# A change to a kernel

A Trainium2 kernel in raw Bass. Each change is traced through the code before it is run; then its result is given, and at the end why.

## The inputs

From the reference program:

~~~python
kernel_name = 'mk_cond_resid_d4_seqx_r2_4bebe5'
~~~

The reference program's inputs, by name, type and shape:

~~~text
x: float32 [32, 128, 2048]
cond_128: float32 [32, 128]
fside_S_0: float32 [128]
L0_cond_W0: float32 [128, 128]
L0_cond_b0: float32 [128]
L0_cond_W1: float32 [128, 128]
L0_cond_b1: float32 [128]
L0_cond_W2: float32 [128, 8]
L0_cond_b2: float32 [8]
L0_cond_weight: float32 [8, 128, 128, 1]
L0_cond_bias_k: float32 [8, 128]
L1_cond_weight: float32 [128, 32, 9]
L1_cond_c_weight: float32 [128, 128]
L2_cond_W0: float32 [128, 128]
L2_cond_b0: float32 [128]
L2_cond_W1: float32 [128, 128]
L2_cond_b1: float32 [128]
L2_cond_W2: float32 [128, 8]
L2_cond_b2: float32 [8]
L2_cond_weight: float32 [8, 128, 128, 1]
L2_cond_bias_k: float32 [8, 128]
L3_cond_W0: float32 [128, 128]
L3_cond_b0: float32 [128]
L3_cond_W1: float32 [128, 128]
L3_cond_b1: float32 [128]
L3_cond_W2: float32 [128, 8]
L3_cond_b2: float32 [8]
L3_cond_weight: float32 [8, 128, 128, 1]
L3_cond_bias_k: float32 [8, 128]
~~~

## The kernel

This version passes the check below. Parts that the changes do not touch are left out, as marked.

~~~python
import itertools
from contextlib import ExitStack
import concourse.bass as bass
from concourse import mybir
F32 = mybir.dt.float32
F32R = mybir.dt.float32r
ALU = mybir.AluOpType
ACT = mybir.ActivationFunctionType
AX_X = mybir.AxisListType.X
P = 128
B = 32
L = 2048
K = 8
PH = 4
G = 4
CG = P // G
T = L // PH
TAPS = 9
SHIFTS = 3
TAPMATS = SHIFTS * PH
NL = 3
OG = 16
NOG = P // OG
HO = OG // 2
HALF_ROWS = P // 2
ROUND = 2
ROUNDS = NOG // ROUND
MIXES = NL * ROUNDS
DMA = 16
PAIR = 2
QUAD = 4
HALVES = 2
PER = PH // HALVES
YBUFS = 4
CONV_A = 18
LAG = 3
LAST_WAIT = 5
# ... lines 38 to 41 left out
N_ONES = N_B2 + K
NB = NL * B
NET_COLS = N_ONES + NB
def half_rows(h):
    return slice(HALF_ROWS * h, HALF_ROWS * (h + 1))
def rows(g):
    return slice(CG * g, CG * (g + 1))
def wait(eng, semaphore, value):
    if value > 0:
        eng.wait_ge(semaphore, value)
def cond_resid_kernel(nc, x, net, consts, mix, bias, conv, c_weight, w3, out):
    with ExitStack() as ctx:
        def sb(name, shape, dt=F32):
            return ctx.enter_context(nc.sbuf_tensor(name, shape, dt))
        def sem(name):
            return ctx.enter_context(nc.semaphore(name))
        def two(name, shape, dt=F32):
            return [sb(f"{name}{j}", shape, dt) for j in range(2)]
        x_sb = two("x_sb", [P, G, T])
        x_hi = two("x_hi", [P, PER, T], F32R)
# ... lines 62 to 71 left out
        a0_rep = sb("a0_rep", [P, 2, G, PAIR, P])
# ... lines 73 to 81 left out
        eye_sb, diagonal_sb = consts_sb[:, 0:P], consts_sb[:, P:P + OG]
        mask_sb = consts_sb[:, P + OG:P + OG + HO]
        fside_sb, eye32_sb = consts_sb[:, P + OG + HO:P + OG + HO + G], consts_sb[:, P + OG + HO + G:]
        a0_dram = nc.dram_tensor("a0_pairs", [B // PAIR, P, PAIR * P], F32).ap()
        m_dram = nc.dram_tensor("m_pairs", [B // PAIR, P, PAIR * P], F32).ap()
        conv_f = sb("conv_f", [P, TAPMATS, P])
        cw_sb = sb("cw_sb", [P, G, P])
        bias_sb = sb("bias_sb", [K, NL, P])
        att3_sb = sb("att3_sb", [P, B])
        hid0 = sb("hid0", [P, NL, B])
        hid1 = sb("hid1", [P, NL, B])
        lmax = sb("lmax", [NB, 1])
        lsub = sb("lsub", [NB, K])
        lexp = sb("lexp", [NB, K])
        lsum = sb("lsum", [NB, 1])
        linv = sb("linv", [NB, 1])
        exps = sb("exps", [NB, 2, K, HO])
        inverses = sb("inverses", [NB, NB])
        att_hi = sb("att_hi", [P, NL, B], F32R)
        att_t = sb("att_t", [K, NL, B])
        c2_att = sb("c2_att", [P, NOG, B])
        def by_og(flat, at):
            return flat[:, at:at + NOG * P].rearrange("p (g m) -> p g m", g=NOG)
        m_flat = m_all[:].rearrange("p n m -> p (n m)")
        mix_f = [by_og(m_flat, NOG * P * n) for n in range(NL)]
        mix_diagonal = [m_flat[:, NOG * P * n:NOG * P * n + NOG * (P + OG)].rearrange(
            "p (g m) -> p g m", g=NOG)[:, :, 0:OG] for n in range(NL)]
        bias2_rows = by_og(a0_rep[:].rearrange("p s g k m -> p (s g k m)"), NOG * P)[0:K]
        rep_flat = m_rep[:].rearrange("p s g k m -> p (s g k m)")
        net_sb = rep_flat[:, 0:NET_COLS]
        w3_sb = by_og(rep_flat, NOG * P)
        x2_flat = [[b[:].rearrange("p g t -> p (g t)") for b in pair] for pair in (x2_hi, x2_lo)]
        mix_parts = [[by_og(x2_flat[half][n // 2], NOG * P * (n % 2)) for half in range(2)] for n in range(NL)]
        def by_batch(flat, at):
            return flat[:, at:at + B * HO].rearrange("p (b o) -> p b o", b=B)
        spread = [[by_batch(b[:].rearrange("p j m -> p (j m)"), 0) for b in (conv_hi, conv_lo)]]
        spread += [[by_batch(x2_flat[half][1], NOG * P + B * HO * n) for half in range(2)] for n in range(NL - 1)]
# ... lines 119 to 125 left out
        def banks(name, n):
            return ctx.enter_context(nc.psum_tensor(name, [P, n, T], F32))
        cv_ps = banks("cv_ps", G)
        aux_ps = banks("aux_ps", G)
        net_loaded = sem("net_loaded")
        net2_loaded = sem("net2_loaded")
        consts_loaded = sem("consts_loaded")
        mix_loaded = [sem(f"mix_loaded{n}") for n in range(NL)]
        bias_loaded = sem("bias_loaded")
        conv_loaded = sem("conv_loaded")
        e_loaded = sem("e_loaded")
        x_loaded = [sem(f"x_loaded{j}") for j in range(2)]
        x_first = [sem(f"x_first{j}") for j in range(2)]
        a0_rep_loaded = [sem(f"a0_rep_loaded{j}") for j in range(2)]
        m_rep_loaded = [sem(f"m_rep_loaded{j}") for j in range(2)]
        stored = [sem(f"stored{j}") for j in range(YBUFS)]
# ... lines 142 to 149 left out
        exp_done = sem("exp_done")
        exps_ready = sem("exps_ready")
        linv_made = sem("linv_made")
        inverses_made = sem("inverses_made")
        att_made = sem("att_made")
        att_split = sem("att_split")
        att3_ready = sem("att3_ready")
        att_t_made = sem("att_t_made")
        att_t_ready = sem("att_t_ready")
        spread_hi = [sem(f"spread_hi{n}") for n in range(NL)]
        spread_lo = [sem(f"spread_lo{n}") for n in range(NL)]
        mix_split = [sem(f"mix_split{n}") for n in range(NL)]
        mix_made = sem("mix_made")
        mix_eyed = [sem(f"mix_eyed{n}") for n in range(NL)]
        mix_out_v = sem("mix_out_v")
        mix_out_a = sem("mix_out_a")
        c_made = sem("c_made")
        bias_out = sem("bias_out")
        c2_att_ready = sem("c2_att_ready")
        e_made = sem("e_made")
# ... lines 170 to 176 left out
        x_hi_done = sem("x_hi_done")
        x_lo_done = sem("x_lo_done")
        l0_done = sem("l0_done")
# ... lines 180 to 188 left out
        RING = len(prep_ps)
        MIX_RING = 3
        def mix_bank(n, half):
            return (*prep_ps, aux_ps[:, 2, :], aux_ps[:, 3, :])[2 * (n % MIX_RING) + half]
        def mix_columns(n, half):
            layer, j = n // ROUNDS, ROUND * OG * (n % ROUNDS)
            to = a0_all if layer == 0 else a23_all[layer - 1]
            return to[:, :, j:j + ROUND * OG].rearrange("p b (g h o) -> p h g b o", g=ROUND, h=2)[:, half]
        h_ps = [[cv_ps[:, h, 0:B]] + [aux_ps[:, 2 * h + n, 0:B] for n in range(NL - 1)] for h in range(2)]
        logits_ps = cv_ps[:, 2, 0:K]
        d_ps = aux_ps[:, 1, 128:128 + G * B].rearrange("p (g n) -> p g n", g=G)
        c2_ps = aux_ps[:, 3, 256:256 + NOG * B].rearrange("p (g n) -> p g n", g=NOG)
        c0_ps = aux_ps[:, 1, 256:256 + B]
        att_ps = aux_ps[:, 0, 0:NB].rearrange("p (n b) -> p n b", b=B)
        att_lo_ps = aux_ps[:, 0, 128:128 + NB].rearrange("p (n b) -> p n b", b=B)
        att_t_ps = aux_ps[0:K, 1, 0:NB].rearrange("k (n b) -> k n b", b=B)
        QUAD_RING = RING - 1
        e_ps = prep_ps[QUAD_RING][:, 0:B]
        block = ctx.enter_context(nc.Block())
        @block.sync
        def _(sp):
            def load_half(n, h):
                sp.dma_start(x_sb[n % 2][:, PER * h:PER * (h + 1)],
                             x[n, :, PER * h:PER * (h + 1), :]).then_inc(x_first[h], DMA)
            def load(n):
                wait(sp, x_lo_done, HALVES * (n - 1))
                sp.dma_start(x_sb[n % 2][:], x[n]).then_inc(x_loaded[n % 2], DMA)
            def save(src, scratch, first, last, saved):
                sp.dma_start(scratch[first:last].rearrange("q p x -> p q x"),
                             src[:, PAIR * first:PAIR * last, :].rearrange("p (q n) m -> p q (n m)",
                                                                           n=PAIR)).then_inc(saved, DMA)
            def replicate(scratch, dst, loaded, pair, phases):
                for p in phases:
                    sp.dma_start(dst[rows(p), pair % 2].rearrange("c g n m -> c g (n m)"),
                                 scratch[pair].rearrange("(g c) x -> c g x", g=G)).then_inc(loaded[pair % 2], DMA)
            def replicate_a0(pair, phases):
                if pair < B // PAIR:
                    sp.wait_ge(a0_saved[min(pair, 1)], DMA)
                    wait(sp, a0_split, 2 * PAIR * (pair - 1))
                    replicate(a0_dram, a0_rep, a0_rep_loaded, pair, phases)
            def replicate_m(pair, phases):
                if pair < B // PAIR:
                    sp.wait_ge(m_saved[min(PAIR * pair // QUAD, 1)], DMA)
                    wait(sp, m_split, 2 * PAIR * (pair - 1))
                    replicate(m_dram, m_rep, m_rep_loaded, pair, phases)
            def store_last(p):
                k = HALVES * (B - 1) + p // PER
                if p % 2 == 0:
                    sp.wait_ge(y_out, PH * (B - 1) + p // 2 + 1)
                else:
                    sp.wait_ge(last_out, p // 2 + 1)
                sp.dma_start(out[B - 1, :, p, :], y_all[:, k % YBUFS, p % PER]).then_inc(stored[k % YBUFS], DMA)
            def store(n, h):
                k = HALVES * n + h
                sp.wait_ge(y_out, PH * n + PER * (h + 1))
                sp.dma_start(out[n, :, PER * h:PER * (h + 1), :], y_all[:, k % YBUFS]).then_inc(stored[k % YBUFS], DMA)
            sp.dma_start(net_sb[:, :N_W1], net[:, :N_W1]).then_inc(net_loaded, DMA)
            sp.dma_start(net_sb[:, N_W1:], net[:, N_W1:]).then_inc(net2_loaded, DMA)
            sp.dma_start(mix_f[0], mix[:, 0]).then_inc(mix_loaded[0], DMA)
            sp.dma_start(consts_sb[:], consts).then_inc(consts_loaded, DMA)
            for n in range(1, NL):
                sp.dma_start(mix_f[n], mix[:, n]).then_inc(mix_loaded[n], DMA)
            sp.dma_start(cw_sb[:], c_weight).then_inc(bias_loaded, DMA)
            sp.dma_start(bias_sb[:], bias[:, :NL * P].rearrange("k (n m) -> k n m", n=NL)).then_inc(bias_loaded, DMA)
            load_half(0, 0)
            load_half(0, 1)
            sp.dma_start(conv_f[:], conv).then_inc(conv_loaded, DMA)
            sp.dma_start(bias2_rows, bias[:, NL * P:].rearrange("k (g m) -> k g m", g=NOG)).then_inc(e_loaded, DMA)
            sp.dma_start(w3_sb, w3).then_inc(e_loaded, DMA)
            load(1)
            sp.wait_ge(mix_out_v, ROUNDS)
            sp.wait_ge(mix_out_a, ROUNDS)
            save(a0_all, a0_dram, 0, 1, a0_saved[0])
            replicate_a0(0, range(PH))
            save(a0_all, a0_dram, 1, B // PAIR, a0_saved[1])
            load(2)
            sp.wait_ge(c_made, 1)
            replicate_a0(1, range(PH))
            sp.wait_ge(m_out, 1)
            save(m_all, m_dram, 0, QUAD // PAIR, m_saved[0])
            sp.wait_ge(e_made, 1)
            sp.wait_ge(bias_out, 2)
            replicate_m(0, range(PH))
            load(3)
            sp.wait_ge(m_out, B // QUAD)
            save(m_all, m_dram, QUAD // PAIR, B // PAIR, m_saved[1])
            for n in range(B):
# ... lines 276 to 289 left out
        def _(pe):
            def hidden(layer, n):
                pe.wait_ge(net2_loaded if layer else net_loaded, DMA)
                if layer:
                    pe.wait_ge(gelus[0], n + 1)
                w, a = (w1_sb[:, n, :], hid0[:, n, :]) if layer else (w0_sb[:, n, :], cond_sb)
                pe.matmul(h_ps[layer][n], w, a, start=True, stop=True).then_inc(h_made[layer], 1)
            def logits():
                pe.matmul(logits_ps[0:NB], ones_sb, b2_sb, start=True, stop=False, skip_group_check=True)
                for n in range(NL):
                    pe.wait_ge(gelus[1], n + 1)
                    mm = pe.matmul(logits_ps[rows(n)], hid1[:, n, :], w2_sb[:, n, :], start=False, stop=True,
                                   skip_group_check=True)
                mm.then_inc(logits_made, 1)
            def attention():
                pe.wait_ge(exps_ready, 1)
                pe.wait_ge(inverses_made, 1)
                pe.matmul(att_ps.rearrange("p n b -> p (n b)"), exps[:].rearrange("q h k o -> q (h k o)"),
                          inverses[:], start=True, stop=True).then_inc(att_made, 1)
                pe.matmul(att_t_ps.rearrange("k n b -> k (n b)"), lexp[:], inverses[:], start=True,
                          stop=True).then_inc(att_t_made, 1)
            def warm(n):
                for _ in range(n):
                    pe.matmul(prep_ps[RING - 1][:, 0:P], w0_sb[:, 0, :], w0_sb[:, 1, :], start=True, stop=True)
            def bias_d():
                pe.wait_ge(bias_loaded, 2 * DMA)
                pe.wait_ge(att_t_ready, 1)
                for g in range(G):
                    pe.matmul(d_ps[:, g, :], cw_sb[:, g, :], cond_sb, start=True, stop=True)
            def mixture(n):
                layer, j = n // ROUNDS, n % ROUNDS
                wait(pe, mix_out_v, n + 1 - MIX_RING)
                wait(pe, mix_out_a, n + 1 - MIX_RING)
                (w_hi, w_lo), (a_hi, a_lo) = mix_parts[layer], spread[layer]
                for k, (w, a) in enumerate(((w_hi, a_hi), (w_lo, a_hi), (w_hi, a_lo))):
                    if j == 0:
                        pe.wait_ge(mix_split[layer], min(k, 1) + 1)
                        pe.wait_ge((spread_hi, spread_lo)[k // 2][layer], 1)
                    for i in range(ROUND):
                        for h in range(2):
                            mm = pe.matmul(mix_bank(n, h)[:, B * HO * i:B * HO * (i + 1)],
                                           w[half_rows(h), ROUND * j + i, :],
                                           a[half_rows(h)].rearrange("p b o -> p (b o)"), start=(k == 0 and i == 0),
                                           stop=(k == 2), skip_group_check=True)
                mm.then_inc(mix_made, 1)
            def quad_product(m):
                if m == 0:
                    pe.wait_ge(mix_out_v, MIXES)
                    pe.wait_ge(mix_out_a, MIXES)
                wait(pe, m_out, m + 1 - QUAD_RING)
                for k in range(QUAD):
                    n = QUAD * m + k
                    mm = pe.matmul(prep_ps[m % QUAD_RING][:, P * k:P * (k + 1)], a23_all[0][:, n, :],
                                   a23_all[1][:, n, :], start=True, stop=True)
                mm.then_inc(m_made, 1)
            def bias_0():
                pe.matmul(c0_ps, bias_sb[:, 0, :], att_t[:, 0, :], start=True, stop=True)
            def bias_2(groups):
                pe.wait_ge(e_loaded, 2 * DMA)
                for g in groups:
                    mm = pe.matmul(c2_ps[:, g, :], bias2_rows[:, g, :], att_t[:, 1, :], start=True, stop=True)
                return mm
            def bias_e(groups):
                if 0 in groups:
                    pe.wait_ge(c2_att_ready, 1)
                    for n in range(1, NL):
                        pe.matmul(e_ps, bias_sb[:, n, :], att_t[:, n, :], start=(n == 1), stop=False)
                for g in groups:
                    mm = pe.matmul(e_ps, w3_sb[:, g, :], c2_att[:, g, :], start=False, stop=(g == NOG - 1))
                return mm
            def layer0_steps(n, p):
                if n == 0 and p == 0:
                    pe.wait_ge(spread_lo[NL - 1], 1)
                    pe.wait_ge(att_t_ready, 1)
                    pe.wait_ge(c2_att_ready, 1)
                    pe.wait_ge(bias_out, 2)
                pe.wait_ge(a0_split, 2 * (n + 1))
                wait(pe, y_out, PH * (n - 3) + p + 1)
                i, steps = 0, 3 * G
                for g in range(G):
                    h = g // PER
                    if g % PER == 0:
                        pe.wait_ge(x_lo_done, HALVES * n + h + 1)
                    for w, a in ((a0_hi, x_hi), (a0_lo, x_hi), (a0_hi, x_lo)):
                        mm = pe.matmul(aux_ps[:, p, :], w[n % 2][rows(p), g, :], a[h][rows(p), g % PER, :],
                                       start=(i == 0), stop=(i == steps - 1))
                        i += 1
                        if i == steps:
                            mm.then_inc(l0_done, 1)
                        yield
# ... lines 380 to 397 left out
            def out_bank(n, p):
                return (cv_ps if n == B - 1 else aux_ps)[:, p, :]
# ... lines 400 to 415 left out
            def lane(g):
                for _ in range(LAG * g):
                    yield
                for n in range(B - 1):
                    yield from layer0_steps(n + 1, g)
                    conv = conv_steps(n, g)
                    if 0 < n < B - 2:
                        yield from itertools.islice(conv, CONV_A)
                        yield from out_steps(n - 1, g)
                    yield from conv
                yield from out_steps(B - 3, g)
                yield from conv_steps(B - 1, g)
                yield from out_steps(B - 2, g)
                for _ in range(LAST_WAIT - LAG * g):
                    yield
                yield from out_steps(B - 1, g)
            def in_turn(quads):
                while sum([next(q, True) is None for q in quads]):
                    pass
            for n in range(NL):
                hidden(0, n)
            for n in range(NL):
                hidden(1, n)
            logits()
            warm(4)
            attention()
            for n in range(MIXES):
                mixture(n)
            bias_d()
            bias_0()
            quad_product(0)
            bias_2(range(0, 4))
            quad_product(1)
            bias_2(range(4, NOG)).then_inc(c_made, 1)
            quad_product(2)
            quad_product(3)
            in_turn([layer0_steps(0, p) for p in range(PH)])
            quad_product(4)
            bias_e(range(0, 4))
            quad_product(5)
            bias_e(range(4, NOG)).then_inc(e_made, 1)
            quad_product(6)
            quad_product(7)
            in_turn([lane(g) for g in range(G)])
        @block.scalar
        def _(act):
            def gelu(layer, n):
                bias, to = ((b0_sb, hid0), (b1_sb, hid1))[layer]
                act.wait_ge(h_made[layer], n + 1)
                nc.scalar.activation(to[:, n, :], h_ps[layer][n], ACT.Gelu, bias=bias[:, n:n + 1]).then_inc(gelus[layer], 1)
            def mix_evacuate(n):
                act.wait_ge(mix_made, n + 1)
                nc.scalar.activation(mix_columns(n, 1),
                                     mix_bank(n, 1).rearrange("p (g b o) -> p g b o", g=ROUND, b=B),
                                     ACT.Identity).then_inc(mix_out_a, 1)
            for layer in range(2):
                for n in range(NL):
                    gelu(layer, n)
            act.wait_ge(logits_less_max, 1)
            nc.scalar.activation(lexp[:], lsub[:], ACT.Exp).then_inc(exp_done, 1)
            act.wait_ge(exp_done, 1)
            nc.scalar.activation(exps[:], lexp[:].unsqueeze(1).unsqueeze(3).to_broadcast([NB, 2, K, HO]),
                                 ACT.Identity).then_inc(exps_ready, 1)
            act.wait_ge(consts_loaded, DMA)
            act.wait_ge(linv_made, 1)
            nc.scalar.activation(inverses[:], eye_sb[0:NB, 0:NB], ACT.Identity,
                                 scale=linv[:]).then_inc(inverses_made, 1)
            def split_x_hi(h):
                act.wait_ge(x_first[h], DMA)
                nc.scalar.activation(x_hi[h][:], x_sb[0][:, PER * h:PER * (h + 1)], ACT.Identity).then_inc(x_hi_done, 1)
            def split_mix_hi(n):
                act.wait_ge(mix_eyed[n], 1)
                nc.scalar.activation(mix_parts[n][0], mix_f[n], ACT.Identity).then_inc(mix_split[n], 1)
            def x1_out(n):
                for p in range(PH):
                    act.wait_ge(l0_done, PH * n + p + 1)
                    nc.scalar.activation(x1_hi[n % 2][:, p, 1:T + 1], aux_ps[:, p, :], ACT.Identity,
                                         bias=c0_all[:, n:n + 1]).then_inc(x1_hi_done, 1)
            def x2_out(n):
                for g in range(G):
                    act.wait_ge(conv_done, PH * n + g + 1)
                    nc.scalar.activation(x2_hi[n % 2][:, g, :], cv_ps[:, g, :], ACT.Identity,
                                         bias=d_all[:, n, g:g + 1]).then_inc(x2_hi_done, 1)
            def evacuate_y(n, phases=range(PH)):
                for p in phases:
                    k = HALVES * n + p // PER
                    if p % PER == 0:
                        wait(act, stored[k % YBUFS], DMA * (k // YBUFS))
                    act.wait_ge(y_done, PH * n + p + 1)
                    bank = cv_ps if n == B - 1 else aux_ps
                    nc.scalar.activation(y_all[:, k % YBUFS, p % PER, :], bank[:, p, :], ACT.Identity,
                                         bias=e_all[:, n:n + 1]).then_inc(y_out, 1)
            def m_evacuate(m):
                act.wait_ge(m_made, m + 1)
                nc.scalar.activation(m_all[:, QUAD * m:QUAD * (m + 1), :].rearrange("p n m -> p (n m)"),
                                     prep_ps[m % QUAD_RING], ACT.Identity).then_inc(m_out, 1)
            split_mix_hi(1)
            split_mix_hi(2)
            for n in range(MIXES):
                mix_evacuate(n)
            split_x_hi(0)
            split_x_hi(1)
            for m in range(4):
                m_evacuate(m)
            act.wait_ge(bias_out, 2)
            x1_out(0)
            for m in range(4, B // QUAD):
                m_evacuate(m)
            for n in range(B):
                if 0 < n:
                    x2_out(n - 1)
                if n + 1 < B:
                    x1_out(n + 1)
                if n == 1:
                    act.wait_ge(e_out, 1)
                if 0 < n < B - 2:
                    evacuate_y(n - 1)
            evacuate_y(B - 3)
            x2_out(B - 1)
            evacuate_y(B - 2)
            evacuate_y(B - 1, range(0, PH, 2))
        @block.gpsimd
        def _(pool):
            for j in range(2):
                for buf in (x1_hi[j], x1_lo[j]):
                    nc.gpsimd.memset(buf[:, :, 0:T + 2:T + 1].bitcast(F32), 0.0).then_inc(zero_cols, 1)
            def add_identity(n):
                pool.wait_ge(mix_loaded[n], DMA)
                nc.gpsimd.tensor_tensor(mix_diagonal[n], mix_diagonal[n],
                                        diagonal_sb.unsqueeze(1).to_broadcast([P, NOG, OG]),
                                        ALU.add).then_inc(mix_eyed[n], 1)
            def split_mix_lo(n):
                pool.wait_ge(mix_eyed[n], 1)
                pool.wait_ge(mix_split[n], 1)
                nc.gpsimd.tensor_tensor(mix_parts[n][1], mix_f[n], mix_parts[n][0].bitcast(F32),
                                        ALU.subtract).then_inc(mix_split[n], 1)
            def split_a0(n):
                pair = n // PAIR
                src = a0_rep[:, pair % 2, :, n % PAIR, :]
                pool.wait_ge(a0_rep_loaded[pair % 2], DMA * PH * (pair // 2 + 1))
                wait(pool, l0_done, PH * (n - 1))
                nc.gpsimd.tensor_copy(a0_hi[n % 2][:], src).then_inc(a0_split, 1)
                pool.wait_ge(a0_split, 2 * n + 1)
                nc.gpsimd.tensor_tensor(a0_lo[n % 2][:], src, a0_hi[n % 2][:].bitcast(F32),
                                        ALU.subtract).then_inc(a0_split, 1)
            def split_m(n):
                pair = n // PAIR
                src = m_rep[:, pair % 2, :, n % PAIR, :]
                pool.wait_ge(m_rep_loaded[pair % 2], DMA * PH * (pair // 2 + 1))
                wait(pool, y_done, PH * (n - 1))
                nc.gpsimd.tensor_copy(m_hi[n % 2][:], src).then_inc(m_split, 1)
                pool.wait_ge(m_split, 2 * n + 1)
                nc.gpsimd.tensor_tensor(m_lo[n % 2][:], src, m_hi[n % 2][:].bitcast(F32),
                                        ALU.subtract).then_inc(m_split, 1)
            pool.wait_ge(consts_loaded, DMA)
            add_identity(0)
            add_identity(1)
            split_mix_lo(0)
            add_identity(2)
            split_mix_lo(1)
            split_mix_lo(2)
            pool.wait_ge(conv_loaded, DMA)
            for q in range(PH):
                centre = conv_f[:, PH + q, rows(q)]
                nc.gpsimd.tensor_tensor(centre, centre, eye32_sb, ALU.add).then_inc(pool_chain, 1)
            pool.wait_ge(pool_chain, PH)
            pool.wait_ge(mix_made, ROUNDS)
            nc.gpsimd.tensor_copy(conv_hi[:], conv_f[:]).then_inc(conv_split, 1)
            pool.wait_ge(conv_split, 1)
            nc.gpsimd.tensor_tensor(conv_lo[:], conv_f[:], conv_hi[:].bitcast(F32), ALU.subtract).then_inc(conv_split, 1)
            split_a0(0)
            split_a0(1)
            for n in range(B):
                if n + 2 < B:
                    split_a0(n + 2)
                split_m(n)
        @block.vector
        def _(dve):
            steps = [0]
            def after(ins):
                steps[0] += 1
                ins.then_inc(chain, 1)
                dve.wait_ge(chain, steps[0])
            def mix_evacuate(n):
                dve.wait_ge(mix_made, n + 1)
                nc.vector.tensor_copy(mix_columns(n, 0),
                                      mix_bank(n, 0).rearrange("p (g b o) -> p g b o", g=ROUND,
                                                               b=B)).then_inc(mix_out_v, 1)
            def split_x_lo(n, h):
                dve.wait_ge(x_hi_done, HALVES * n + h + 1)
                nc.vector.tensor_tensor(x_lo[h][:], x_sb[n % 2][:, PER * h:PER * (h + 1)], x_hi[h][:].bitcast(F32),
                                        ALU.subtract).then_inc(x_lo_done, 1)
            def split_x(n, h):
                dve.wait_ge(x_loaded[n % 2], DMA * ((n + 1) // 2 if n % 2 else n // 2))
                wait(dve, l0_done, PH * n)
                nc.vector.tensor_copy(x_hi[h][:], x_sb[n % 2][:, PER * h:PER * (h + 1)]).then_inc(x_hi_done, 1)
                split_x_lo(n, h)
            def x1_out(n):
                for p in range(PH):
                    dve.wait_ge(x1_hi_done, PH * n + p + 1)
                    nc.vector.scalar_tensor_tensor(x1_lo[n % 2][:, p, 1:T + 1], aux_ps[:, p, :], c0_all[:, n:n + 1],
                                                   x1_hi[n % 2][:, p, 1:T + 1].bitcast(F32), ALU.add,
                                                   ALU.subtract).then_inc(x1_lo_done, 1)
            def x2_out(n):
                for g in range(G):
                    dve.wait_ge(x2_hi_done, PH * n + g + 1)
                    nc.vector.scalar_tensor_tensor(x2_lo[n % 2][:, g, :], cv_ps[:, g, :], d_all[:, n, g:g + 1],
                                                   x2_hi[n % 2][:, g, :].bitcast(F32), ALU.add,
                                                   ALU.subtract).then_inc(x2_lo_done, 1)
            def spread_part(layer, half):
                src = (att_ps, att_lo_ps)[half][:, layer, :]
                nc.vector.tensor_tensor(spread[layer][half], src.unsqueeze(2).to_broadcast([P, B, HO]),
                                        mask_sb.unsqueeze(1).to_broadcast([P, B, HO]),
                                        ALU.mult).then_inc((spread_hi, spread_lo)[half][layer], 1)
            dve.wait_ge(mix_eyed[0], 1)
            nc.vector.tensor_copy(mix_parts[0][0], mix_f[0]).then_inc(mix_split[0], 1)
            dve.wait_ge(logits_made, 1)
            after(nc.vector.tensor_reduce(lmax[:], logits_ps[0:NB], AX_X, ALU.max))
            nc.vector.tensor_tensor(lsub[:], logits_ps[0:NB], lmax[:].to_broadcast([NB, K]),
                                    ALU.subtract).then_inc(logits_less_max, 1)
            dve.wait_ge(exp_done, 1)
            after(nc.vector.tensor_reduce(lsum[:], lexp[:], AX_X, ALU.add))
            nc.vector.reciprocal(linv[:], lsum[:]).then_inc(linv_made, 1)
            dve.wait_ge(consts_loaded, DMA)
            dve.wait_ge(att_made, 1)
            spread_part(0, 0)
            nc.vector.tensor_copy(att_hi[:], att_ps).then_inc(att_split, 1)
            dve.wait_ge(att_split, 1)
            nc.vector.tensor_tensor(att_lo_ps, att_ps, att_hi[:].bitcast(F32), ALU.subtract).then_inc(att_split, 1)
            dve.wait_ge(att_split, 2)
            spread_part(0, 1)
            spread_part(1, 0)
            spread_part(1, 1)
            nc.vector.tensor_copy(att3_sb[:], att_ps[:, 2, :]).then_inc(att3_ready, 1)
            dve.wait_ge(att_t_made, 1)
            nc.vector.tensor_copy(att_t[:], att_t_ps).then_inc(att_t_ready, 1)
            mix_evacuate(0)
            spread_part(2, 0)
            mix_evacuate(1)
            spread_part(2, 1)
            for n in range(2, MIXES):
                mix_evacuate(n)
            split_x_lo(0, 0)
            split_x_lo(0, 1)
            dve.wait_ge(c_made, 1)
            nc.vector.tensor_copy(c0_all[:], c0_ps).then_inc(bias_out, 1)
            nc.vector.tensor_tensor(d_all[:].rearrange("p n g -> p g n"), d_ps,
                                    fside_sb.unsqueeze(2).to_broadcast([P, G, B]), ALU.add).then_inc(bias_out, 1)
            dve.wait_ge(att3_ready, 1)
            nc.vector.tensor_tensor(c2_att[:], c2_ps, att3_sb[:].unsqueeze(1).to_broadcast([P, NOG, B]),
                                    ALU.mult).then_inc(c2_att_ready, 1)
            dve.wait_ge(bias_out, 2)
            x1_out(0)
            split_x(1, 0)
            split_x(1, 1)
            dve.wait_ge(e_made, 1)
            nc.vector.tensor_copy(e_all[:], e_ps).then_inc(e_out, 1)
            for n in range(B + 1):
                if 0 < n:
                    x2_out(n - 1)
                if n + 1 < B:
# ... lines 677 to 680 left out
            for p in range(1, PH, 2):
                k = HALVES * (B - 1) + p // PER
                dve.wait_ge(stored[k % YBUFS], DMA * (k // YBUFS))
                dve.wait_ge(y_done, PH * (B - 1) + p + 1)
                nc.vector.tensor_scalar(y_all[:, k % YBUFS, p % PER, :], cv_ps[:, p, :], e_all[:, B - 1:B], None,
                                        ALU.add).then_inc(last_out, 1)
_INS = ["x", "net", "consts", "mix", "bias", "conv", "c_weight", "w3"]
def kernel(**inputs):
# ... lines 689 to 693 left out
    def stack(name, axis):
        return np.stack([a[f"{n}_cond_{name}"] for n in layers], axis=axis)
# ... lines 696 to 703 left out
    def by_phase(m):
        m = m.reshape(m.shape[0], G, 1, CG)
        return np.broadcast_to(m, (m.shape[0], G, PH, CG)).reshape(m.shape[0], G, P)
    def by_columns(m):
        return m.reshape(K, NOG, 2, HO, P).transpose(2, 0, 3, 1, 4).reshape(P, NOG, P)
    w = [a[f"{n}_cond_weight"][..., 0] for n in layers]
    laid = {
# ... lines 711 to 715 left out
                                               np.zeros((P - NL, K + NB), np.float32)])], axis=1),
        "consts": np.concatenate([np.eye(P, dtype=np.float32), np.eye(OG, dtype=np.float32).reshape(2, 1, HO, OG).repeat(K, 1).reshape(P, OG),
                                  np.tile(np.eye(HO, dtype=np.float32), (2 * K, 1)),
                                  by_phase(a["fside_S_0"].reshape(1, P))[0].T,
                                  np.tile(np.eye(CG, dtype=np.float32), (G, 1))], axis=1),
        "mix": np.stack([by_columns(w[0]), by_columns(w[1].transpose(0, 2, 1)), by_columns(w[2])], axis=1),
        "bias": np.concatenate([stack("bias_k", 1).reshape(K, NL * P), np.broadcast_to(
            a["L2_cond_bias_k"].reshape(K, NOG, 2, 1, HO), (K, NOG, 2, K, HO)).reshape(K, NOG * P)], axis=1),
        "w3": by_columns(w[2].transpose(0, 2, 1)),
        "conv": conv.reshape(P, TAPMATS, P),
        "c_weight": by_phase(a["L1_cond_c_weight"].T),
    }
    nc = bacc.Bacc("TRN2", target_bir_lowering=False, num_devices=1)
    arrays, args = {}, []
    for name in _INS:
        v = np.ascontiguousarray(laid[name])
        arrays[f"in_{name}_dram"] = v
        args.append(nc.dram_tensor(f"in_{name}_dram", v.shape, mybir.dt.from_np(v.dtype), kind="ExternalInput").ap())
    args.append(nc.dram_tensor("out_dram", (B, P, PH, T), F32, kind="ExternalOutput").ap())
# ... lines 735 to 738 left out
~~~

## The check

Each version is built for the chip and then run in the instruction-level simulator with its race detector on. The run must end, and the outputs must be finite and agree with the reference within bounds. A version can fail by a data race, a semaphore race, a deadlock, NaN or inf, wrong values, a read of memory that it has not written, or a refusal by the build. The simulator fills memory that was never written with NaN and refuses most reads of bytes that still belong to an earlier tile.

## Change 1, to the kernel above

~~~diff
--- before.py
+++ after.py
@@ -87,7 +87,8 @@
         conv_f = sb("conv_f", [P, TAPMATS, P])
         cw_sb = sb("cw_sb", [P, G, P])
         bias_sb = sb("bias_sb", [K, NL, P])
-        att3_sb = sb("att3_sb", [P, B])
+        att3_diag = sb("att3_diag", [K, K, B])
+        ones_k = sb("ones_k", [K, P])
         hid0 = sb("hid0", [P, NL, B])
         hid1 = sb("hid1", [P, NL, B])
         lmax = sb("lmax", [NB, 1])
@@ -99,17 +100,16 @@
         inverses = sb("inverses", [NB, NB])
         att_hi = sb("att_hi", [P, NL, B], F32R)
         att_t = sb("att_t", [K, NL, B])
-        c2_att = sb("c2_att", [P, NOG, B])
+        c2_att = sb("c2_att", [P, K, B])
         def by_og(flat, at):
             return flat[:, at:at + NOG * P].rearrange("p (g m) -> p g m", g=NOG)
         m_flat = m_all[:].rearrange("p n m -> p (n m)")
         mix_f = [by_og(m_flat, NOG * P * n) for n in range(NL)]
         mix_diagonal = [m_flat[:, NOG * P * n:NOG * P * n + NOG * (P + OG)].rearrange(
             "p (g m) -> p g m", g=NOG)[:, :, 0:OG] for n in range(NL)]
-        bias2_rows = by_og(a0_rep[:].rearrange("p s g k m -> p (s g k m)"), NOG * P)[0:K]
         rep_flat = m_rep[:].rearrange("p s g k m -> p (s g k m)")
         net_sb = rep_flat[:, 0:NET_COLS]
-        w3_sb = by_og(rep_flat, NOG * P)
+        w3_sb = rep_flat[:, K * P:2 * K * P].rearrange("p (k m) -> p k m", k=K)
         x2_flat = [[b[:].rearrange("p g t -> p (g t)") for b in pair] for pair in (x2_hi, x2_lo)]
         mix_parts = [[by_og(x2_flat[half][n // 2], NOG * P * (n % 2)) for half in range(2)] for n in range(NL)]
         def by_batch(flat, at):
@@ -153,7 +153,8 @@
         inverses_made = sem("inverses_made")
         att_made = sem("att_made")
         att_split = sem("att_split")
-        att3_ready = sem("att3_ready")
+        ones_set = sem("ones_set")
+        att3_diag_ready = sem("att3_diag_ready")
         att_t_made = sem("att_t_made")
         att_t_ready = sem("att_t_ready")
         spread_hi = [sem(f"spread_hi{n}") for n in range(NL)]
@@ -197,7 +198,8 @@
         h_ps = [[cv_ps[:, h, 0:B]] + [aux_ps[:, 2 * h + n, 0:B] for n in range(NL - 1)] for h in range(2)]
         logits_ps = cv_ps[:, 2, 0:K]
         d_ps = aux_ps[:, 1, 128:128 + G * B].rearrange("p (g n) -> p g n", g=G)
-        c2_ps = aux_ps[:, 3, 256:256 + NOG * B].rearrange("p (g n) -> p g n", g=NOG)
+        c2_ps = aux_ps[:, 1, 256 + B:256 + 2 * B]
+        att3_ps = aux_ps[:, 0, 256:256 + K * B].rearrange("p (k n) -> p k n", k=K)
         c0_ps = aux_ps[:, 1, 256:256 + B]
         att_ps = aux_ps[:, 0, 0:NB].rearrange("p (n b) -> p n b", b=B)
         att_lo_ps = aux_ps[:, 0, 128:128 + NB].rearrange("p (n b) -> p n b", b=B)
@@ -246,15 +248,14 @@
             sp.dma_start(net_sb[:, N_W1:], net[:, N_W1:]).then_inc(net2_loaded, DMA)
             sp.dma_start(mix_f[0], mix[:, 0]).then_inc(mix_loaded[0], DMA)
             sp.dma_start(consts_sb[:], consts).then_inc(consts_loaded, DMA)
+            sp.dma_start(cw_sb[:], c_weight).then_inc(bias_loaded, DMA)
             for n in range(1, NL):
                 sp.dma_start(mix_f[n], mix[:, n]).then_inc(mix_loaded[n], DMA)
-            sp.dma_start(cw_sb[:], c_weight).then_inc(bias_loaded, DMA)
-            sp.dma_start(bias_sb[:], bias[:, :NL * P].rearrange("k (n m) -> k n m", n=NL)).then_inc(bias_loaded, DMA)
+            sp.dma_start(bias_sb[:], bias.rearrange("k (n m) -> k n m", n=NL)).then_inc(bias_loaded, DMA)
             load_half(0, 0)
             load_half(0, 1)
             sp.dma_start(conv_f[:], conv).then_inc(conv_loaded, DMA)
-            sp.dma_start(bias2_rows, bias[:, NL * P:].rearrange("k (g m) -> k g m", g=NOG)).then_inc(e_loaded, DMA)
-            sp.dma_start(w3_sb, w3).then_inc(e_loaded, DMA)
+            sp.dma_start(w3_sb, w3.rearrange("p (k m) -> p k m", k=K)).then_inc(e_loaded, DMA)
             load(1)
             sp.wait_ge(mix_out_v, ROUNDS)
             sp.wait_ge(mix_out_a, ROUNDS)
@@ -262,7 +263,6 @@
             replicate_a0(0, range(PH))
             save(a0_all, a0_dram, 1, B // PAIR, a0_saved[1])
             load(2)
-            sp.wait_ge(c_made, 1)
             replicate_a0(1, range(PH))
             sp.wait_ge(m_out, 1)
             save(m_all, m_dram, 0, QUAD // PAIR, m_saved[0])
@@ -312,8 +312,7 @@
                 for _ in range(n):
                     pe.matmul(prep_ps[RING - 1][:, 0:P], w0_sb[:, 0, :], w0_sb[:, 1, :], start=True, stop=True)
             def bias_d():
-                pe.wait_ge(bias_loaded, 2 * DMA)
-                pe.wait_ge(att_t_ready, 1)
+                pe.wait_ge(bias_loaded, DMA)
                 for g in range(G):
                     pe.matmul(d_ps[:, g, :], cw_sb[:, g, :], cond_sb, start=True, stop=True)
             def mixture(n):
@@ -342,20 +341,22 @@
                     mm = pe.matmul(prep_ps[m % QUAD_RING][:, P * k:P * (k + 1)], a23_all[0][:, n, :],
                                    a23_all[1][:, n, :], start=True, stop=True)
                 mm.then_inc(m_made, 1)
-            def bias_0():
+            def biases():
+                pe.wait_ge(bias_loaded, 2 * DMA)
+                pe.wait_ge(ones_set, 1)
+                pe.wait_ge(att3_diag_ready, 1)
                 pe.matmul(c0_ps, bias_sb[:, 0, :], att_t[:, 0, :], start=True, stop=True)
-            def bias_2(groups):
-                pe.wait_ge(e_loaded, 2 * DMA)
-                for g in groups:
-                    mm = pe.matmul(c2_ps[:, g, :], bias2_rows[:, g, :], att_t[:, 1, :], start=True, stop=True)
-                return mm
-            def bias_e(groups):
-                if 0 in groups:
+                pe.matmul(att3_ps.rearrange("p k n -> p (k n)"), ones_k[:], att3_diag[:].rearrange("j k n -> j (k n)"),
+                          start=True, stop=True)
+                pe.matmul(c2_ps, bias_sb[:, 1, :], att_t[:, 1, :], start=True, stop=True).then_inc(c_made, 1)
+            def bias_e(options):
+                if 0 in options:
+                    pe.wait_ge(e_loaded, DMA)
                     pe.wait_ge(c2_att_ready, 1)
                     for n in range(1, NL):
                         pe.matmul(e_ps, bias_sb[:, n, :], att_t[:, n, :], start=(n == 1), stop=False)
-                for g in groups:
-                    mm = pe.matmul(e_ps, w3_sb[:, g, :], c2_att[:, g, :], start=False, stop=(g == NOG - 1))
+                for k in options:
+                    mm = pe.matmul(e_ps, w3_sb[:, k, :], c2_att[:, k, :], start=False, stop=(k == K - 1))
                 return mm
             def layer0_steps(n, p):
                 if n == 0 and p == 0:
@@ -437,23 +438,19 @@
             for n in range(NL):
                 hidden(1, n)
             logits()
-            warm(4)
+            warm(2)
+            bias_d()
+            warm(1)
             attention()
             for n in range(MIXES):
                 mixture(n)
-            bias_d()
-            bias_0()
-            quad_product(0)
-            bias_2(range(0, 4))
-            quad_product(1)
-            bias_2(range(4, NOG)).then_inc(c_made, 1)
-            quad_product(2)
-            quad_product(3)
+            biases()
+            for m in range(5):
+                quad_product(m)
+            bias_e(range(0, 4))
             in_turn([layer0_steps(0, p) for p in range(PH)])
-            quad_product(4)
-            bias_e(range(0, 4))
             quad_product(5)
-            bias_e(range(4, NOG)).then_inc(e_made, 1)
+            bias_e(range(4, K)).then_inc(e_made, 1)
             quad_product(6)
             quad_product(7)
             in_turn([lane(g) for g in range(G)])
@@ -480,9 +477,11 @@
             act.wait_ge(linv_made, 1)
             nc.scalar.activation(inverses[:], eye_sb[0:NB, 0:NB], ACT.Identity,
                                  scale=linv[:]).then_inc(inverses_made, 1)
-            def split_x_hi(h):
-                act.wait_ge(x_first[h], DMA)
-                nc.scalar.activation(x_hi[h][:], x_sb[0][:, PER * h:PER * (h + 1)], ACT.Identity).then_inc(x_hi_done, 1)
+            def split_x_hi(n, h):
+                act.wait_ge((x_loaded[1] if n else x_first[h]), DMA)
+                wait(act, l0_done, PH * n)
+                wait(act, x_hi_done, (HALVES * n + h) * n)
+                nc.scalar.activation(x_hi[h][:], x_sb[n][:, PER * h:PER * (h + 1)], ACT.Identity).then_inc(x_hi_done, 1)
             def split_mix_hi(n):
                 act.wait_ge(mix_eyed[n], 1)
                 nc.scalar.activation(mix_parts[n][0], mix_f[n], ACT.Identity).then_inc(mix_split[n], 1)
@@ -513,13 +512,14 @@
             split_mix_hi(2)
             for n in range(MIXES):
                 mix_evacuate(n)
-            split_x_hi(0)
-            split_x_hi(1)
-            for m in range(4):
+            split_x_hi(0, 0)
+            split_x_hi(0, 1)
+            for m in range(5):
                 m_evacuate(m)
             act.wait_ge(bias_out, 2)
             x1_out(0)
-            for m in range(4, B // QUAD):
+            split_x_hi(1, 1)
+            for m in range(5, B // QUAD):
                 m_evacuate(m)
             for n in range(B):
                 if 0 < n:
@@ -536,6 +536,7 @@
             evacuate_y(B - 1, range(0, PH, 2))
         @block.gpsimd
         def _(pool):
+            nc.gpsimd.memset(ones_k[:], 1.0).then_inc(ones_set, 1)
             for j in range(2):
                 for buf in (x1_hi[j], x1_lo[j]):
                     nc.gpsimd.memset(buf[:, :, 0:T + 2:T + 1].bitcast(F32), 0.0).then_inc(zero_cols, 1)
@@ -569,8 +570,8 @@
                                         ALU.subtract).then_inc(m_split, 1)
             pool.wait_ge(consts_loaded, DMA)
             add_identity(0)
+            split_mix_lo(0)
             add_identity(1)
-            split_mix_lo(0)
             add_identity(2)
             split_mix_lo(1)
             split_mix_lo(2)
@@ -610,8 +611,8 @@
                 wait(dve, l0_done, PH * n)
                 nc.vector.tensor_copy(x_hi[h][:], x_sb[n % 2][:, PER * h:PER * (h + 1)]).then_inc(x_hi_done, 1)
                 split_x_lo(n, h)
-            def x1_out(n):
-                for p in range(PH):
+            def x1_out(n, phases=range(PH)):
+                for p in phases:
                     dve.wait_ge(x1_hi_done, PH * n + p + 1)
                     nc.vector.scalar_tensor_tensor(x1_lo[n % 2][:, p, 1:T + 1], aux_ps[:, p, :], c0_all[:, n:n + 1],
                                                    x1_hi[n % 2][:, p, 1:T + 1].bitcast(F32), ALU.add,
@@ -627,12 +628,12 @@
                 nc.vector.tensor_tensor(spread[layer][half], src.unsqueeze(2).to_broadcast([P, B, HO]),
                                         mask_sb.unsqueeze(1).to_broadcast([P, B, HO]),
                                         ALU.mult).then_inc((spread_hi, spread_lo)[half][layer], 1)
-            dve.wait_ge(mix_eyed[0], 1)
-            nc.vector.tensor_copy(mix_parts[0][0], mix_f[0]).then_inc(mix_split[0], 1)
             dve.wait_ge(logits_made, 1)
             after(nc.vector.tensor_reduce(lmax[:], logits_ps[0:NB], AX_X, ALU.max))
             nc.vector.tensor_tensor(lsub[:], logits_ps[0:NB], lmax[:].to_broadcast([NB, K]),
                                     ALU.subtract).then_inc(logits_less_max, 1)
+            dve.wait_ge(mix_eyed[0], 1)
+            nc.vector.tensor_copy(mix_parts[0][0], mix_f[0]).then_inc(mix_split[0], 1)
             dve.wait_ge(exp_done, 1)
             after(nc.vector.tensor_reduce(lsum[:], lexp[:], AX_X, ALU.add))
             nc.vector.reciprocal(linv[:], lsum[:]).then_inc(linv_made, 1)
@@ -646,9 +647,11 @@
             spread_part(0, 1)
             spread_part(1, 0)
             spread_part(1, 1)
-            nc.vector.tensor_copy(att3_sb[:], att_ps[:, 2, :]).then_inc(att3_ready, 1)
             dve.wait_ge(att_t_made, 1)
             nc.vector.tensor_copy(att_t[:], att_t_ps).then_inc(att_t_ready, 1)
+            nc.vector.tensor_tensor(att3_diag[:], att_t_ps[:, 2, :].unsqueeze(1).to_broadcast([K, K, B]),
+                                    eye_sb[0:K, 0:K].unsqueeze(2).to_broadcast([K, K, B]),
+                                    ALU.mult).then_inc(att3_diag_ready, 1)
             mix_evacuate(0)
             spread_part(2, 0)
             mix_evacuate(1)
@@ -661,13 +664,13 @@
             nc.vector.tensor_copy(c0_all[:], c0_ps).then_inc(bias_out, 1)
             nc.vector.tensor_tensor(d_all[:].rearrange("p n g -> p g n"), d_ps,
                                     fside_sb.unsqueeze(2).to_broadcast([P, G, B]), ALU.add).then_inc(bias_out, 1)
-            dve.wait_ge(att3_ready, 1)
-            nc.vector.tensor_tensor(c2_att[:], c2_ps, att3_sb[:].unsqueeze(1).to_broadcast([P, NOG, B]),
+            nc.vector.tensor_tensor(c2_att[:], att3_ps, c2_ps.unsqueeze(1).to_broadcast([P, K, B]),
                                     ALU.mult).then_inc(c2_att_ready, 1)
+            split_x(1, 0)
             dve.wait_ge(bias_out, 2)
-            x1_out(0)
-            split_x(1, 0)
-            split_x(1, 1)
+            x1_out(0, range(0, PER))
+            split_x_lo(1, 1)
+            x1_out(0, range(PER, PH))
             dve.wait_ge(e_made, 1)
             nc.vector.tensor_copy(e_all[:], e_ps).then_inc(e_out, 1)
             for n in range(B + 1):
@@ -719,9 +722,8 @@
                                   by_phase(a["fside_S_0"].reshape(1, P))[0].T,
                                   np.tile(np.eye(CG, dtype=np.float32), (G, 1))], axis=1),
         "mix": np.stack([by_columns(w[0]), by_columns(w[1].transpose(0, 2, 1)), by_columns(w[2])], axis=1),
-        "bias": np.concatenate([stack("bias_k", 1).reshape(K, NL * P), np.broadcast_to(
-            a["L2_cond_bias_k"].reshape(K, NOG, 2, 1, HO), (K, NOG, 2, K, HO)).reshape(K, NOG * P)], axis=1),
-        "w3": by_columns(w[2].transpose(0, 2, 1)),
+        "bias": stack("bias_k", 1).reshape(K, NL * P),
+        "w3": w[2].transpose(2, 0, 1).reshape(P, K * P),
         "conv": conv.reshape(P, TAPMATS, P),
         "c_weight": by_phase(a["L1_cond_c_weight"].T),
     }
~~~

### Trace

1. The hunks, in order.
   - SBUF: `att3_sb` becomes `att3_diag` [8,8,32] and `ones_k` [8,128]. `c2_att` becomes [P,K,B]. `bias2_rows` goes, and `w3_sb` is a [P,8,128] view.
   - Semaphores: `att3_ready` becomes `ones_set` and `att3_diag_ready`.
   - PSUM: `c2_ps` moves to aux bank 1, columns 288..319. `att3_ps` is aux bank 0, columns 256..511.
   - sync: the `cw_sb` load moves ahead of mix 1 and 2. `bias_sb` takes the whole `bias`. The bias2 load and one `c_made` wait go.
   - tensor: `bias_d` waits `bias_loaded` at 16 and runs before `attention`. `biases()` and a per-option `bias_e` are new, and the quads are reordered.
   - scalar: `split_x_hi(n, h)` also serves image 1, half 1. Five quads are evacuated before `x1_out(0)`.
   - gpsimd: memset of `ones_k`, and `split_mix_lo(0)` before `add_identity(1)`.
   - vector: the mix 0 split moves after the logits. `att3_diag` and the new `c2_att` product are made, and `x1_out(0)` is divided.
   - host: new layouts for `bias` and `w3`.

2. Space: added are 8*32*4 = 1024 B and 128*4 = 512 B, less 128 B for `att3_sb`; `c2_att` keeps 1024 B. Growth is 1408 B per partition. Some buffers are left out, so the total cannot be formed.

3. Values and layout. `w3_sb` covers `rep_flat` columns 1024..2047, the same range as before because NOG*P = K*P = 1024. The host gives w3 as (in, k, out), and `bias_e` sums over k of W_k times `c2_att[:, k, :]`. `att3_diag[j,k,n]` = att[k,n] when j = k, else 0; the ones matmul sums over j and puts att[k,n] on all 128 partitions. Times `c2_ps[p,n]`, that is the wanted factor. `bias` is 3*128 = 384 columns, viewed as 3 by 128. The arithmetic is sound.

4. Is `cw_sb` complete when `bias_d` reads it? The read is `pe.wait_ge(bias_loaded, DMA)` and then `cw_sb[:, g, :]`. The increments are `sp.dma_start(cw_sb[:], c_weight).then_inc(bias_loaded, DMA)` and, two mix loads later, `sp.dma_start(bias_sb[:], ...).then_inc(bias_loaded, DMA)`. Sync has no wait between them, so both transfers can be in flight, and together they bring the semaphore to 32.

5. Could queue order save the value 16? The Trainium skill's DMA page says that a transfer completes through separate increments from up to 16 DMA engines, and that completion is not FIFO per issuing engine. It warns that two DMAs in flight on one semaphore can let the smaller wait pass early. Here `cw_sb` spans 128 partitions, so k = 16. `bias_sb` has 8 partitions, so at most 8 engines carry it and the sequencer writes the other 8 increments at once. Eight increments from `cw_sb` plus those 8 already make 16 while part of `cw_sb` is missing. Does anything hold the `bias_sb` load back until the wait has passed? No sync wait precedes it. The old wait asked for 2*DMA, the total, which is safe. This suspicion stays open as a fault.

6. Is this the kernel's usual pattern? `x_first` is one semaphore per half, `mix_loaded` one per layer and `a0_saved` one per save. `load(3)` shares `x_loaded[1]` with `load(1)` but waits `x_lo_done` 4, which follows the consumer's wait. `a0_rep_loaded` is awaited at 4*16 per pair, a whole group. None of these is a partial count with a second transfer in flight, so the new wait is unlike them.

7. `bias_d` in aux bank 1: columns 128..255 were untouched, and `h_ps[0][2]` in that bank was read by gelu(0,2). `hidden(1,2)` waits `gelus[0]` 3 before `bias_d`, so scalar is done. The later start in `att_t_ps` clears bits but keeps data, so `d_ps` survives. The same holds for c0 and c2.

8. The new vector product: `nc.vector.tensor_tensor(c2_att[:], att3_ps, c2_ps.unsqueeze(1)..., ALU.mult)`. Its inputs are aux bank 0 and aux bank 1, both PSUM. The old one had `att3_sb` in SBUF as its second input. The Trainium skill's PSUM page allows at most one PSUM tensor input on VectorE: the second reads as zeros on the chip, with no error reported. `c2_att` would then be 0 and `e_all` lose a term. This is a second fault. Whether the builder refuses it or the simulator computes it is not shown by any printed line.

9. Other reads in `biases()`: `ones_k` is set by gpsimd and awaited through `ones_set`. `att_t` is copied on vector before `att3_diag`, on a FIFO queue, and `att3_diag_ready` is awaited. `bias_sb` is covered by `bias_loaded` 32. `att3_ps` shares aux bank 0 with `att_ps`; the last reader, `spread_part(2, 1)`, is awaited by mixture layer 2 through `spread_lo[2]`. `layer0_steps(0, 0)` rewrites that bank only after `c2_att_ready`. Those close.

10. Removed waits. `replicate_a0(1)` dropped `c_made`, which protected `bias2_rows` in `a0_rep` slot 1; that alias is gone. `replicate_m(0)` still waits `e_made`, and `w3_sb` sits in slot 1 anyway. `e_ps` is prep bank 3 while quads rotate over banks 0..2, so splitting `bias_e` around layer 0 keeps its bits.

11. Image 1's split. Vector's `split_x(1, 0)` waits `l0_done` 4 and raises `x_hi_done` to 3. Scalar's `split_x_hi(1, 1)` waits `x_loaded[1]` 16, `l0_done` 4 and `x_hi_done` (2+1)*1 = 3, then makes it 4. `split_x_lo(1, 1)` waits 4. For n = 0 the extra waits are 0 and skipped. Scalar's `x1_out(0)` needs only `l0_done` and `bias_out` 2, which vector raises before this, so there is no cycle.

12. Deadlock over the moved mix split: gpsimd's `split_mix_lo(0)` waits for vector's copy, which waits `mix_eyed[0]` and `logits_made`. Scalar waits `mix_eyed[1]` only after `inverses`, and vector needs nothing from that later scalar work before its copy. Quad 4 needs `m_out` 2, and scalar evacuates five quads first. No cycle appears.

13. Weighing: step 5 is met first in the run, at the first `bias_d` matmul before attention, and the ambiguity of the count follows from printed lines alone. Step 8 comes later in execution and would come first only if the build rejects two PSUM inputs. The forecast is a semaphore race on `bias_loaded` at 16, with a build refusal of `c2_att` as the main alternative.

Verdict before the run: it fails with a semaphore race (chance of passing: 10 in 100).

### Result

The version was refused by the build.

~~~text
AssertionError: tensor_tensor: in0 and in1 cannot both be in PSUM; an instruction reads at most one non-scalar input from PSUM (copy one to SBUF first)
  line 737, in kernel: cond_resid_kernel(nc, *args)
  line 593, in cond_resid_kernel: @block.vector
  line 667, in _: nc.vector.tensor_tensor(c2_att[:], att3_ps, c2_ps.unsqueeze(1).to_broadcast([P, K, B]),
~~~

## Trying a fix

Step 8 found it: line 667 gives `tensor_tensor` both `att3_ps` and `c2_ps` in PSUM. The repair here puts one in SBUF and waits; the 32-column `c2_ps` goes into dead `hid0`. Step 5's shared `bias_loaded` and an unordered overwrite of `aux_ps` are mended too.

~~~diff
--- before.py
+++ after.py
@@ -132,4 +132,5 @@
         consts_loaded = sem("consts_loaded")
         mix_loaded = [sem(f"mix_loaded{n}") for n in range(NL)]
+        cw_loaded = sem("cw_loaded")
         bias_loaded = sem("bias_loaded")
         conv_loaded = sem("conv_loaded")
@@ -249,5 +250,5 @@
             sp.dma_start(mix_f[0], mix[:, 0]).then_inc(mix_loaded[0], DMA)
             sp.dma_start(consts_sb[:], consts).then_inc(consts_loaded, DMA)
-            sp.dma_start(cw_sb[:], c_weight).then_inc(bias_loaded, DMA)
+            sp.dma_start(cw_sb[:], c_weight).then_inc(cw_loaded, DMA)
             for n in range(1, NL):
                 sp.dma_start(mix_f[n], mix[:, n]).then_inc(mix_loaded[n], DMA)
@@ -313,5 +314,5 @@
                     pe.matmul(prep_ps[RING - 1][:, 0:P], w0_sb[:, 0, :], w0_sb[:, 1, :], start=True, stop=True)
             def bias_d():
-                pe.wait_ge(bias_loaded, DMA)
+                pe.wait_ge(cw_loaded, DMA)
                 for g in range(G):
                     pe.matmul(d_ps[:, g, :], cw_sb[:, g, :], cond_sb, start=True, stop=True)
@@ -343,5 +344,5 @@
                 mm.then_inc(m_made, 1)
             def biases():
-                pe.wait_ge(bias_loaded, 2 * DMA)
+                pe.wait_ge(bias_loaded, DMA)
                 pe.wait_ge(ones_set, 1)
                 pe.wait_ge(att3_diag_ready, 1)
@@ -366,4 +367,6 @@
                     pe.wait_ge(bias_out, 2)
                 pe.wait_ge(a0_split, 2 * (n + 1))
+                if n == 1:
+                    pe.wait_ge(x1_lo_done, p + 1)
                 wait(pe, y_out, PH * (n - 3) + p + 1)
                 i, steps = 0, 3 * G
@@ -665,5 +668,6 @@
             nc.vector.tensor_tensor(d_all[:].rearrange("p n g -> p g n"), d_ps,
                                     fside_sb.unsqueeze(2).to_broadcast([P, G, B]), ALU.add).then_inc(bias_out, 1)
-            nc.vector.tensor_tensor(c2_att[:], att3_ps, c2_ps.unsqueeze(1).to_broadcast([P, K, B]),
+            after(nc.vector.tensor_copy(hid0[:, 0, :], c2_ps))
+            nc.vector.tensor_tensor(c2_att[:], att3_ps, hid0[:, 0, :].unsqueeze(1).to_broadcast([P, K, B]),
                                     ALU.mult).then_inc(c2_att_ready, 1)
             split_x(1, 0)
~~~

The product reads one PSUM input, after `chain` confirms the copy; `hid0` was last read before `logits_made`. `cw_loaded` counts one transfer. `split_x(1, 0)` now precedes `x1_out(0)`, so `x_lo_done` 3 no longer protects `aux_ps`; `x1_lo_done` p + 1 does, with no cycle in printed lines. One semaphore is added, SBUF none. Left-out uses of `hid0` or of these semaphores, and a hidden second race, remain the risk. Chance of passing: 83 in 100.

The patched version passed the check.

The run confirms that the build accepts the patched version and that it passes the check; it was not run on a chip. Moving `c2_ps` through `hid0` cures the refused product. No run tested `cw_loaded` or the `x1_lo_done` wait alone, so no run shows either hunk to be needed; both rest on reading the printed lines. The added wait holds the start of each phase of image 1's layer 0 until `x1_out(0)` has read that phase's bank. That left-out lines do not use `hid0` was a guess.

## Why change 1 failed

The deciding rule is a limit on operands: a VectorE instruction may read at most one non-scalar input from PSUM, as the build's assertion and the Trainium skill's PSUM page both state. `unsqueeze` and `to_broadcast` change only the access pattern, not the memory. The assertion fires while the vector block is being built, so no semaphore value or timing takes part. Before the change, `att3_sb`, an SBUF copy, was the other input of the product and kept it within the limit.

The trace in hindsight. Step 8 found the instruction, both PSUM operands and the rule, but closed with "Whether the builder refuses it or the simulator computes it is not shown by any printed line". Step 13 then ranked by execution order: "`bias_d` matmul before attention". It kept the build's refusal only as the alternative, without weighing that an operand rule can be checked before any run. The check says that each version is built first, and both memory spaces are known at build time. A certain breach of an operand rule therefore belonged ahead of a race that needs the program to run.

The suspicion of steps 4 and 5 was a wait for 16 on `bias_loaded` with two transfers in flight. No run tested it: the refused version never ran, and the patched version gives `cw_sb` its own semaphore. Step 11 looked at image 1's split for a cycle but not for what `x_lo_done` 3 had protected. Before the change the vector queue raised it after `x1_out(0)` had read `aux_ps`; the change raises it earlier. The patched version waits `x1_lo_done` there, so this too was never run unmended.

To carry over. When a change moves a tensor input of any VectorE instruction from SBUF to PSUM, check the memory of its other tensor input too; a pointer scalar does not count. If both are in PSUM, and the instruction is not one of the `MATCH_VALUE_LOAD` pairs that the PSUM page exempts, rank the build's refusal ahead of any race that appears only in a run.
